# A change to a kernel

A Trainium2 kernel in raw Bass. Each change is traced through the code before it is run; then its result is given, and at the end why.

## The inputs

From the reference program:

~~~python
kernel_name = 'mk_gps_d2_gnn_r16_a771d1'
~~~

The reference program's inputs, by name, type and shape:

~~~text
x: float32 [625, 1024]
src: int32 [20000]
dst: int32 [20000]
edge_type_8: int32 [20000]
L0_gnn_weight: float32 [8, 1024, 1024]
L0_gnn_root: float32 [1024, 1024]
L0_gnn_bias: float32 [1024]
L0_gnn_w_gate: float32 [2048, 1024]
L0_gnn_b_gate: float32 [1024]
L0_mix_Wq: float32 [1024, 1024]
L0_mix_bq: float32 [1024]
L0_mix_Wk: float32 [1024, 1024]
L0_mix_bk: float32 [1024]
L0_mix_Wv: float32 [1024, 1024]
L0_mix_bv: float32 [1024]
L0_mix_Wo: float32 [1024, 1024]
L0_mix_bo: float32 [1024]
L0_ffn_q_nw: float32 [255, 1024]
L0_ffn_q_nb: float32 [255]
L0_ffn_q_w1: float32 [256, 1024, 16]
L0_ffn_q_b1: float32 [256, 16]
L0_ffn_q_w2: float32 [256, 16, 1024]
L0_ffn_q_b2: float32 [256, 1024]
L0_ffn_k_nw: float32 [255, 1024]
L0_ffn_k_nb: float32 [255]
L0_ffn_k_w1: float32 [256, 1024, 16]
L0_ffn_k_b1: float32 [256, 16]
L0_ffn_k_w2: float32 [256, 16, 1024]
L0_ffn_k_b2: float32 [256, 1024]
L0_ffn_v_nw: float32 [255, 1024]
L0_ffn_v_nb: float32 [255]
L0_ffn_v_w1: float32 [256, 1024, 16]
L0_ffn_v_b1: float32 [256, 16]
L0_ffn_v_w2: float32 [256, 16, 1024]
L0_ffn_v_b2: float32 [256, 1024]
L0_ffn_f_nw: float32 [255, 1024]
L0_ffn_f_nb: float32 [255]
L0_ffn_f_w1: float32 [256, 1024, 16]
L0_ffn_f_b1: float32 [256, 16]
L0_ffn_f_w2: float32 [256, 16, 1024]
L0_ffn_f_b2: float32 [256, 1024]
L1_gnn_W: float32 [1024, 1024]
L1_gnn_b: float32 [1024]
L1_mix_Wq: float32 [1024, 1024]
L1_mix_bq: float32 [1024]
L1_mix_Wk: float32 [1024, 1024]
L1_mix_bk: float32 [1024]
L1_mix_Wv: float32 [1024, 1024]
L1_mix_bv: float32 [1024]
L1_mix_Wo: float32 [1024, 1024]
L1_mix_bo: float32 [1024]
L1_ffn_index_b: int32 [128]
L1_ffn_index_t: int32 [128]
L1_ffn_sw1: float32 [512, 1024]
L1_ffn_sb1: float32 [512]
L1_ffn_sw2: float32 [512, 1024]
L1_ffn_sb2: float32 [512]
L1_ffn_sw3: float32 [1024, 512]
L1_ffn_sb3: float32 [1024]
L1_ffn_s_ln_g: float32 [512]
L1_ffn_s_ln_b: float32 [512]
L1_ffn_sg_w: float32 [1, 1024]
L1_ffn_sg_b: float32 [1]
L1_ffn_eg_w: float32 [8, 1024]
L1_ffn_eg_b: float32 [8]
L1_ffn_exp_bias: float32 [8]
L1_ffn_ew1: float32 [8, 512, 1024]
L1_ffn_eb1: float32 [8, 512]
L1_ffn_ew2: float32 [8, 512, 1024]
L1_ffn_eb2: float32 [8, 512]
L1_ffn_ew3: float32 [8, 1024, 512]
L1_ffn_eb3: float32 [8, 1024]
L1_ffn_sel_ln_g: float32 [512]
L1_ffn_sel_ln_b: float32 [512]
~~~

## The kernel

This version passes the check below. Parts that the changes do not touch are left out, as marked.

~~~python
from contextlib import ExitStack
import numpy as np
import concourse.bass as bass
from concourse import mybir
F32 = mybir.dt.float32
BF16 = mybir.dt.bfloat16
F32R = mybir.dt.float32r
I32 = mybir.dt.int32
U32 = mybir.dt.uint32
U16 = mybir.dt.uint16
F16 = mybir.dt.float16
ALU = mybir.AluOpType
ACT = mybir.ActivationFunctionType
AX_X = mybir.AxisListType.X
N = 625
T = 125
NT = N // T
HC = 313
NC2 = 2 * HC
D = 1024
P = 128
KC = D // P
R = 8
E = 20000
E_P = 125
BUCKETS = R * NT
# ... lines 27 to 37 left out
HID = 512
HK = HID // P
RING = 8
PAIRS = 4
PACKS = (E + BUCKETS * (PACK - 1)) // PACK
# ... lines 43 to 48 stand in the diff
                  ("q_nb", 2), ("k_nb", 2), ("v_nb", 2), ("f_nb", 2),
                  ("q_b1", GROUPS), ("k_b1", GROUPS), ("v_b1", GROUPS), ("f_b1", GROUPS),
                  ("row_leaf", GROUPS), ("rights", 2),
                  ("gnn1_b", 8), ("mix1_bq", 8), ("mix1_bo", 8),
                  ("sb1", 4), ("sb2", 4), ("sb3", 8), ("ln_g", 4), ("ln_b", 4)]:
    COLS[_name] = _at
# ... lines 55 to 66 left out
BESIDE = [("q0", m) for m in range(4, 8)] + [("o0", m) for m in range(8)] + [("root", m) for m in range(8)]
def packs_beside(name, m):
    if (name, m) not in BESIDE:
        return range(0)
    at = BESIDE.index((name, m))
    return range(at * PACKS // len(BESIDE), (at + 1) * PACKS // len(BESIDE))
AT, SLOT, JOB = {}, [], {}
def _job(name, i, slot):
    AT[name, i] = len(SLOT)
    JOB.setdefault(name, len(SLOT))
    SLOT.append(slot)
_next = 0
for _name, _n in ([(f"ln0_back{_t}", 1) for _t in range(NT)] + [("gate_x", 8)] + mix_jobs(0) + [("root", 8)]
# ... lines 80 to 93 left out
                  + norm_jobs("ln3") + [("shared", 8), ("lns", 2), ("so", 8), ("gather", 1),
                     ("moe_sel", 1), ("onehotT", 1), ("eb3", 1), ("exp", 4 * EXPERTS), ("hit", 1),
                     ("coef", 1), ("scat", 8)]):
    for _i in range(_n):
        if packs_beside(_name, _i):
            for _p in packs_beside(_name, _i):
                _job("pack", _p, 2 + _p % 2)
            _job(_name, _i, BESIDE.index((_name, _i)) % 2)
            _next = 0
# ... lines 103 to 110 stand in the diff
STAGES = (["norm0", "u", "x_mixed", "adj", "rank_q", "passed_q", "rank_k", "passed_k", "found_q",
           "rank_v", "passed_v", "found_k", "found_v", "y", "rank_f", "passed_f", "found_f", "x_ffn0",
           "norm1m", "x_mixed1", "sh", "gather", "onehot"]
# ... lines 114 to 116 left out
class Count:
# ... lines 118 to 121 left out
    def next(self, by=1):
        self.n += by
        return self.now()
# ... lines 125 to 129 left out
    def enter(self, i, per):
        self.turn = i * per
        self.rounds = i * (per // PAIRS)
    def leave(self, turns_left, per):
        self.turn = 0
        self.rounds = 0
        self.n += turns_left * per
def gps_kernel(nc, x_tok, xT, wts, tree_w, tree_b2, tree_tab, edges, cols, mix_rows, head_rows, tree, ident_rows, gate_cols, gate_rows, eb12, eb3,
# ... lines 138 to 140 left out
    with ctx:
        at_byte = {}
        def sb(name, shape, dt=F32):
            at_byte[name] = (nc.sbuf_base + 31) // 32 * 32
            return ctx.enter_context(nc.sbuf_tensor(name, shape, dt))
        def rounded_view(name, of, n, skip=0):
            return nc.alloc_sbuf_tensor_at(name, [P, n], F32R, offset=at_byte[of] + 4 * skip)
        def sem(name):
            return ctx.enter_context(nc.semaphore(name))
        x_dram, res_dram, xn_dram = (nc.dram_tensor(n, (P, KC, NC2), F32).ap()
                                     for n in ("x_spill", "residual_spill", "xn_spill"))
        rows_dram = nc.dram_tensor("rows_xn", (N, D), F32).ap()
# ... lines 153 to 159 stand in the diff
        rstd = sb("rstd", [P, NC2])
        ident = sb("ident", [P, P])
        ones = sb("ones", [P, P])
        col = sb("col", [P, NCOLS])
        tree_sb = sb("tree_sb", [P, 2, LEAVES], BF16)
        small = sb("small", [P, 112])
        turns_ln = sb("turns_ln", [P, GROUPS + 2 * STEPS])
        turns = turns_ln[0:1, :]
        iota_n = sb("iota_n", [P, NC2])
        shifted = sb("shifted", [P, 2 * 2 * KC])
        def feat(b):
            return big[:, b, 0:KC * NC2].rearrange("p (k n) -> p k n", k=KC)
        def tok(b):
            return big[0:T, b, :].rearrange("p (t d) -> p t d", t=NT)
        X, XN, B2, B3, B4, B5, B6 = (feat(i) for i in range(7))
        RES, NORMED = (X, XN), (XN, X)
        assert E == E_P * chunks
        packs = PACKS
        slots = 2 * packs
        area = big[:, 4:7, :].rearrange("p a n -> p (a n)")
        counts = area[0:T, 0:BUCKETS * HC].bitcast(U16)
        hot_flat = area[0:E_P, 0:BUCKETS * chunks]
        run_flat = area[0:E_P, 6400:6400 + BUCKETS * chunks]
        passed_packs = area[0:1, 2048:2048 + packs * BUCKETS].rearrange("p (k b) -> p k b", k=packs)
        in_bucket = hot_flat.rearrange("p (b c) -> p b c", b=BUCKETS)
        place = run_flat.rearrange("p (b c) -> p b c", b=BUCKETS)
        records = area[0:E_P, 12800:12800 + 2 * chunks].rearrange("p (c a) -> p c a", a=2)
        place_i = area[0:E_P, 13120:13120 + chunks].bitcast(I32)
        edge_i = area[0:E_P, 13280:13280 + 3 * chunks].bitcast(I32).rearrange("p (a c) -> p a c", a=3)
        edge_f = area[0:E_P, 13760:13760 + 3 * chunks].rearrange("p (a c) -> p a c", a=3)
        bucket_f, place_f = (area[0:E_P, 14240 + 160 * i:14240 + 160 * i + chunks] for i in range(2))
        slot_i = area[0:E_P, 14560:14560 + chunks].bitcast(I32)
        before_b, in_part, in_all, packs_b, ends_b, first_b, packs_bi = (
# ... lines 193 to 199 stand in the diff
        dst_hot = [asum_flat[:, 736 + NC2 * u:736 + NC2 * (u + 1)].bitcast(BF16).rearrange(
            "p (c n) -> p c n", c=2) for u in range(2)]
        pack_out = [asum_flat[0:T, 1990 + HC * u:1990 + HC * (u + 1)].bitcast(BF16) for u in range(2)]
        iota_h = asum_flat[:, 2616:2616 + HC].bitcast(F16)
        no_record = asum_flat[:, 1990:1990 + 2 * slots]
        tri_p = tmp_b[:, 0:P]
        rel = asum[0:T, :, :]
        all_counts = counts[:, 0:NT * NC2]
        high_slot = [rounded_view(f"high_{t}", t, 1024)[:] for t in ("tmp_a", "tmp_b")]
        low_slot = [rounded_view(f"low_{i}", f"ring{i}", 1024)[:] for i in range(RING)]
# ... lines 210 to 217 stand in the diff
            return ap.rearrange("p (h c) -> p h c", h=2)
        def pair(j, rows=P):
            return halves(ps[SLOT[j]][0:rows, :])[:, :, 0:HC]
        piece_in = [sem(f"piece_in{i}") for i in range(RING)]
        pieces_used = sem("pieces_used")
        product_ready = sem("product_ready")
# ... lines 224 to 230 left out
        ones_ready = sem("ones_ready")
# ... lines 232 to 251 left out
        pack_added = sem("pack_added")
        gate_spilled = sem("gate_spilled")
        res_spilled = sem("res_spilled")
        xn_spilled = sem("xn_spilled")
        heads_in = sem("heads_in")
        rel_ready = sem("rel_ready")
# ... lines 258 to 263 stand in the diff
        out_ready = sem("out_ready")
        out_done = sem("out_done")
        tables_in = sem("tables_in")
        x_spilled = sem("x_spilled")
# ... lines 268 to 274 left out
        res_back = sem("res_back")
        xn_back = sem("xn_back")
        shared = sb("hid_plan_heads", [P, 1024])
        hid = shared[:, 0:4 * T].rearrange("p (a t) -> p a t", a=4)
# ... lines 279 to 284 stand in the diff
            return big[:, 6, 1640 + at:1640 + at + n] if f == "k" else big[:, 5, at:at + n]
        def route_bits(f, at):
            return route_part(f, at, NC2).bitcast(BF16).rearrange("p (a n) -> p a n", a=2)
        mask = {f: route_bits(f, 0) for f in "qkvf"}
# ... lines 289 to 291 left out
        perm = {f: route_part(f, 3 * NC2, NT * HC)[0:T].bitcast(BF16).rearrange("p (t n) -> p t n", t=NT)
                for f in "qkv"}
        id_cols = {f: route_part(f, 3 * NC2 + NT * HC, 8)[0:T].bitcast(BF16)[:, 0:3 * NT].rearrange(
            "p (t c) -> p t c", t=NT) for f in "qkvf"}
        over = {f: big[0:GROUPS - 1, 5, 4000 + STEPS * i:4000 + STEPS * (i + 1)] for i, f in enumerate("qkvf")}
        rank_f = {f: turns_ln[0:T, 72 + NT * i:72 + NT * (i + 1)] for i, f in enumerate("qkvf")}
        rv_int = big[0:T, 5, 4200:4210].bitcast(I32)
        rv_cols = big[0:T, 5, 4220:4225].bitcast(BF16).rearrange("p (t c) -> p t c", t=NT)
        tab = big[:, 6, 1120:1120 + 512]
# ... lines 301 to 373 left out
        def _(sp):
            for t in range(NT):
                sp.dma_start(tok(2)[:, t, :], x_tok[:, t, :]).then_inc(x_rows_in[t], 16)
# ... lines 377 to 380 left out
            def load_piece(src, turn=0):
                at = n[0]
                if at >= RING:
                    sp.wait_ge(pieces_used, turn * RING + (at + 1 - RING))
                sp.dma_start(ring[at % RING][:], src).then_inc(piece_in[at % RING], 16)
# ... lines 386 to 426 left out
        def _(pool):
            pool.iota(iota_n[:], [[1, NC2]], base=0, channel_multiplier=0,
                      allow_small_or_imprecise_dtypes=True)
            pool.iota(token_id, [[T, NT]], base=0, channel_multiplier=1,
                      allow_small_or_imprecise_dtypes=True)
            pool.iota(tile_ends, [[T, NT - 1]], base=T, channel_multiplier=0,
                      allow_small_or_imprecise_dtypes=True)
            pool.iota(leaf_less, [[1, EXPERTS]], base=-EXPERTS, channel_multiplier=0,
                      allow_small_or_imprecise_dtypes=True).then_inc(iotas_ready, 1)
# ... lines 436 to 439 left out
            pool.dma_start(xn_rows_dram, tok(2)).then_inc(xn_rows_spilled, 16)
# ... lines 441 to 444 left out
            for c in range(chunks):
                pool.indirect_dma_start(
                    rec_dram, bass.IndirectOffsetOnAxis(ap=place_i[:, c:c + 1].bitcast(U32), axis=0),
# ... lines 448 to 453 left out
            pool.dma_start(xn_dram, XN).then_inc(xn_spilled, 16)
            pool.wait_ge(xn_rows_spilled, 16)
            await_taken(pool, JOB["kv0"] + KC)
# ... lines 457 to 467 stand in the diff
                pool.dma_start(head_of, head_rows).then_inc(rows_in, 16)
            def ranks_hot(f):
                pool.wait_ge(operands_ready, stage(f"rank_{f}"))
                for t in range(NT):
                    ins = pool.tensor_scalar(perm[f][:, t, :], iota_n[0:T, :], rank_f[f][:, t:t + 1], None,
                                             ALU.is_equal)
                ins.then_inc(perm_ready, 1)
            def gather_sorted(f):
                fi = "qkvf".index(f)
                for t in range(NT):
                    pool.indirect_dma_start(
                        tok(3)[:, t, :], None, rows_dram,
                        bass.IndirectOffsetOnAxis(ap=order_i[0:T, fi, t:t + 1].bitcast(U32), axis=0)
                    ).then_inc(sorted_in[f], 16)
            def gather_b2(f):
                fi = "qkvf".index(f)
                for t in range(NT):
                    pool.indirect_dma_start(
                        tok(out_slot[f])[:, t, :], None, tree_b2[fi],
                        bass.IndirectOffsetOnAxis(ap=leaf_i[0:T, fi, t:t + 1].bitcast(U32), axis=0)
# ... lines 488 to 504 left out
            pool.dma_start(rows_dram.rearrange("(t p) d -> p t d", p=T), tok(2)).then_inc(rows_stored, 16)
# ... lines 506 to 540 left out
        def _(pe):
# ... lines 542 to 544 left out
            def mm(o, lhsT, rhs, start, stop, inc=None):
                ins = pe.matmul(o, lhsT, rhs, start=start, stop=stop)
                if inc is not None:
                    ins.then_inc(inc, 1)
                elif held[0]:
                    ins.then_inc(pieces_used, held[0])
                    held[0] = 0
                return ins
            def begin(n=None):
                n = job.n if n is None else n
                if uses(n, SLOT[n]):
                    pe.wait_ge(psum_free[SLOT[n]], job.before(n))
                return ps[SLOT[n]]
# ... lines 558 to 564 left out
            def feature_major(lhs_rhs, between=()):
                acc = begin(job.n + len(between))
                last = len(lhs_rhs) - 1
                for k, (lhsT, rhs) in enumerate(lhs_rhs):
                    for h in range(2):
                        mm(acc[0:lhsT.free_size(), 512 * h:512 * h + HC], lhsT,
                           rhs[:, HC * h:HC * (h + 1)], k == 0, k == last,
                           product_ready if (k, h) == (last, 1) else None)
                    if k < len(between):
                        count_pack(between[k])
                job.next()
            def count_pack(n):
# ... lines 577 to 579 left out
                for c in range(2):
                    for h in range(2):
                        ins = pe.matmul(acc[0:T, 512 * h:512 * h + HC], src_hot[n % 2][:, c, :],
                                        dst_hot[n % 2][:, c, HC * h:HC * (h + 1)], start=c == 0,
                                        stop=c == 1)
                ins.then_inc(product_ready, 1)
# ... lines 586 to 609 left out
            def to_token_major(act):
                for t in range(NT):
                    acc = begin()
                    for k in range(KC):
                        ins = pe.transpose(acc[0:T, P * k:P * (k + 1)], act[:, k, T * t:T * (t + 1)],
                                           ident[:])
                    ins.then_inc(product_ready, 1)
# ... lines 617 to 627 left out
            def rows_of(src, t):
                acc = begin()
                for k in range(KC):
                    ins = pe.transpose(acc[0:T, P * k:P * (k + 1)], src[:, k, T * t:T * (t + 1)], ident[:])
                ins.then_inc(product_ready, 1)
                job.next()
            def turn_back(b, t):
                acc = begin()
                for k in range(KC):
                    at = 512 * (k // 4) + T * (k % 4)
                    ins = pe.transpose(acc[:, at:at + T], tok(b)[:, t, P * k:P * (k + 1)], ident[0:T, 0:T])
                ins.then_inc(product_ready, 1)
# ... lines 640 to 649 left out
            pe.wait_ge(ones_ready, 1)
# ... lines 651 to 660 left out
            pe.matmul(acc[0:E_P, 512:512 + BUCKETS], ones[0:E_P, 0:E_P], in_part, start=True,
                      stop=True).then_inc(product_ready, 1)
            job.next()
            weight_block(XN, 6)
            def mix(layer):
                keys, values = k_tok[layer], v_tok[layer]
                rows = mix_rows_sb[layer]
# ... lines 668 to 671 left out
                for hp in range(KC):
                    acc = begin()
                    for t in range(NT):
                        mm(acc[:, 0:P], keys[:, t, P * hp:P * (hp + 1)], values[:, t, P * hp:P * (hp + 1)],
                           t == 0, t == NT - 1)
                    for t in range(NT):
                        mm(acc[:, 512:514], keys[:, t, P * hp:P * (hp + 1)], ones[0:T, 0:2],
                           t == 0, t == NT - 1, product_ready if t == NT - 1 else None)
# ... lines 680 to 682 left out
                feature_major([(key_sum[:, hp, :], B2[:, hp, :]) for hp in range(KC)])
                pe.wait_ge(operands_ready, stage(("norm0", "norm1m")[layer]))
                for hp in range(KC):
                    feature_major([(head_of[:, P * hp:P * (hp + 1)], mu[0:HEADS, :])])
                    feature_major([(bd[:, hp, :], B2[:, hp, :])])
                taken_all()
                weight_block(B2, name=f"o{layer}")
            mix(0)
# ... lines 691 to 701 stand in the diff
                    low = low_slot[m]
                    high = high_slot[m % 2]
                    pe.wait_ge(low_ready, r * KC + m + 1)
                    acc = begin()
                    for k in range(KC):
                        for w, part in ((high, 0), (high, 1), (low, 0)):
                            for h in range(2):
                                at = NC2 * k + HC * h
                                mm(acc[:, 512 * h:512 * h + HC + 1], w[:, P * k:P * (k + 1)],
                                   mean_parts[part][:, at:at + HC + 1], (k, w is high, part) == (0, True, 0),
                                   k == KC - 1 and w is low,
# ... lines 713 to 718 stand in the diff
            norm("ln1", X, 2)
            def route_leaves(f):
                for nt in range(2):
                    await_one(pe, JOB[f"nodes_{f}{nt}"])
                for lt in range(2):
                    feature_major([(tree_sb[:, nt, P * lt:P * (lt + 1)], signs[f][:, nt, :])
                                   for nt in range(2)])
            def route_keys(f):
                for lt in range(2):
                    await_one(pe, JOB[f"leaves_{f}"] + lt)
                feature_major([(leaf_wide[:, lt, :], mask[f][:, lt, :]) for lt in range(2)])
                acc = begin()
                for t in range(NT):
                    for lt in range(2):
                        mm(acc[0:T, t:t + 1], mask[f][:, lt, T * t:T * (t + 1)], leaf_wide[:, lt, 0:1],
                           lt == 0, lt == 1, product_ready if (t, lt) == (NT - 1, 1) else None)
                job.next()
                acc = begin()
                mm(acc[:, 0:1], tri, cnt[:, 0:1], True, True)
                mm(acc[:, 1:2], ones[:], cnt[:, 0:1], True, False)
# ... lines 739 to 813 left out
            for t in range(NT):
                acc = begin()
                for s in range(NT):
                    at = T * s if s < 4 else 512
                    ins = pe.transpose(acc[0:T, at:at + T], asum[0:T, s, T * t:T * (t + 1)],
                                       ident[0:T, 0:T])
                ins.then_inc(product_ready, 1)
# ... lines 821 to 846 left out
            for t in range(NT):
                await_one(pe, JOB["scores"] + t)
                acc = begin()
                for k in range(NT):
                    at = T * k if k < 4 else 512
                    ins = pe.transpose(acc[0:T, at:at + T], probs[:, t, T * k:T * (k + 1)],
                                       ident[0:T, 0:T])
                ins.then_inc(product_ready, 1)
# ... lines 855 to 920 left out
            pe.transpose(acc[0:EXPERTS, 0:P], onehot, ident[:]).then_inc(product_ready, 1)
# ... lines 922 to 941 left out
            def expert_out(e, parity):
                pe.wait_ge(operands_ready, e + stage("z0"))
                acc = begin()
                for k in range(HK):
                    at = HID * parity + P * k
                    ins = pe.transpose(acc[:, P * k:P * (k + 1)], tmp_b[:, at:at + P], ident[:])
                ins.then_inc(product_ready, 1)
# ... lines 949 to 978 left out
        def _(act):
# ... lines 980 to 982 left out
            def out_ready_at(j):
                act.wait_ge(product_ready, j + 1)
# ... lines 985 to 1007 left out
            def mix_tokens(layer):
# ... lines 1009 to 1013 left out
                for t in range(NT):
                    j = JOB[f"v{layer}"] + t
                    act.activation(v_tok[layer][:, t, :], out_ready_at(j)[0:T, :],
                                   ACT.Copy).then_inc(psum_free[SLOT[j]], 1)
# ... lines 1018 to 1021 left out
            def mix_apply(layer):
                for hp in range(KC):
# ... lines 1024 to 1026 left out
                    act.activation(narrow(turn_buffer(hp)), halves(p[:])[:, :, 0:HC],
                                   ACT.Copy).then_inc(psum_free[SLOT[j]], 1)
            def take_packs(name, m):
                for n in packs_beside(name, m):
                    j = AT["pack", n]
                    p = out_ready_at(j)
                    if n >= 2:
                        act.wait_ge(pack_added, n - 1)
                    act.activation(halves(pack_out[n % 2]), halves(p[0:T, :])[:, :, 0:HC],
                                   ACT.Copy).then_inc(psum_free[SLOT[j]], 1)
            def tree_steps(f):
# ... lines 1038 to 1040 left out
                def hidden(step, parity):
                    g = act.value_load(plan[0:1, fi, 0, bass.ds(step, 1)], min_val=0, max_val=GROUPS - 1)
                    act.wait_ge(product_ready, job.now() + 1)
                    act.activation(hid[:, parity, :], ps[SLOT[job.n]][:, 0:T], func,
                                   bias=col[:, bass.ds(g + COLS[f"{f}_b1"], 1)]).then_inc(from_scalar, 1)
# ... lines 1046 to 1057 left out
            def root_of_var(t, of=ln_scale):
                act.wait_ge(to_scalar, told.next())
                act.activation(of[t % 2], of[t % 2], ACT.Sqrt).then_inc(from_scalar, 1)
            def take_turned(j, dst, t):
                p = out_ready_at(j)
                act.activation(dst[:, :, T * t:T * (t + 1)].rearrange("p (h k) n -> p h k n", h=2),
                               halves(p[:])[:, :, 0:4 * T].rearrange("p h (k n) -> p h k n", k=4),
                               ACT.Copy).then_inc(psum_free[SLOT[j]], 1)
# ... lines 1066 to 1073 left out
            act.dma_start(ident[:], ident_rows).then_inc(ident_in, 16)
# ... lines 1075 to 1080 left out
            for m in range(KC):
                take_block("gate_x", m, B3, "gate_b")
            await_taken(act, JOB["gate_x"] + KC + 1)
# ... lines 1084 to 1094 left out
            def weights_high(r, m):
                act.wait_ge(piece_in[m], 16 * ((6 * KC + KC * r) // RING + 1))
                if (r, m) >= (0, 2):
                    act.wait_ge(product_ready, (AT[f"rel{r}", m - 2] if m >= 2 else AT[f"rel{r - 1}", m + KC - 2]) + 1)
                else:
# ... lines 1100 to 1107 stand in the diff
            for r in range(R):
                for m in range(2):
                    weights_high(r, m)
                for m in range(KC):
# ... lines 1112 to 1117 stand in the diff
                    act.wait_ge(counts_done, 1)
                    act.dma_start(B4, res_dram).then_inc(res_back, 16)
                    act.dma_start(B6, xn_dram).then_inc(xn_back, 16)
# ... lines 1121 to 1126 stand in the diff
            norm("ln1", XN, twice=True)
            act.wait_ge(to_scalar, told.next())
            act.activation(dis, dis, ACT.Sqrt).then_inc(from_scalar, 1)
            for t in range(NT):
# ... lines 1131 to 1133 left out
                act.activation(adj_tmp[:, t, 4 * T:N], p[0:T, 512:512 + T], ACT.Identity,
                               scale=dis[:, t:t + 1]).then_inc(psum_free[SLOT[j]], 1)
            act.drain()
            act.activation(adjT[:, :, 0:N], adj_tmp[:, :, 0:N], ACT.Copy).then_inc(adj_stored, 1)
# ... lines 1138 to 1146 left out
            for t in range(NT):
                act.wait_ge(to_scalar, told.next())
                act.activation(probs[:, t, 0:N], probs[:, t, 0:N], ACT.Exp, bias=row_max[:, t:t + 1],
                               scale=D ** -0.5, accum_out=row_sum[:, t:t + 1]).then_inc(from_scalar, 1)
            for t in range(NT):
                act.activation(y_high[:, t, :], out_ready_at(JOB["tokB"] + t)[0:T, :],
                               ACT.Copy).then_inc(y_high_ready, 1)
            for m in range(KC):
                j = JOB["sort_f"] + m
                act.activation(halves(B4[:, m, :]), halves(out_ready_at(j)[:])[:, :, 0:HC],
                               ACT.Copy).then_inc(psum_free[SLOT[j]], 1)
# ... lines 1158 to 1169 left out
            for c in range(HK):
                j = JOB["shared"] + 2 * c
                act.wait_ge(product_ready, j + 1)
# ... lines 1173 to 1182 left out
            def expert(j, turn=0):
                act.wait_ge(product_ready, turn + (j + 1))
# ... lines 1185 to 1195 left out
        def _(v):
            job = Count()
            heard = Count()
            def product(rows=P):
                v.wait_ge(product_ready, job.now() + 1)
# ... lines 1201 to 1203 left out
            def wide(rows=P):
                v.wait_ge(product_ready, job.now() + 1)
                p = ps[SLOT[job.n]][0:rows, :]
                job.next()
                return p
            def freed():
                return psum_free[SLOT[job.n - 1]]
# ... lines 1211 to 1214 left out
            def norm(name, dst, b, twice=False):
# ... lines 1216 to 1219 left out
                def rows(t):
# ... lines 1221 to 1223 left out
                def variance(t):
# ... lines 1225 to 1227 left out
                    else:
                        v.wait_ge(product_ready, JOB[f"{name}_in{t}"] + 1)
# ... lines 1230 to 1250 left out
                for t in range(NT):
# ... lines 1252 to 1261 left out
                    ins = v.tensor_scalar(tok(b)[:, t, :], rows(t), ln_aggr[u][:, 0:1], ln_scale[u],
                                          ALU.subtract, ALU.mult)
                    ins.then_inc(rows_normed if in_place else psum_free[SLOT[JOB[f"{name}_in{t}"]]], 1)
# ... lines 1265 to 1267 left out
            def layernorm(src, dst, kc, eps, ready, unbiased=False, affine=False):
# ... lines 1269 to 1272 left out
                for k in range(kc):
                    v.tensor_tensor(dst[:, k, :], src[:, k, :], mu[:], ALU.subtract).then_inc(to_scalar, 1)
# ... lines 1275 to 1285 left out
                for k in range(kc):
# ... lines 1287 to 1289 left out
                    else:
                        ins = v.tensor_tensor(dst[:, k, :], dst[:, k, :], rstd[:], ALU.mult)
                if affine:
                    v.drain()
                    for k in range(kc):
                        ins = v.tensor_scalar(dst[:, k, :], dst[:, k, :], bias("ln_b", k), None, ALU.add)
                ins.then_inc(operands_ready, 1)
                assert ready in STAGES
                v.drain()
            def take_token_major(b):
                for t in range(NT):
                    v.tensor_copy(tok(b)[:, t, 0:D], wide(T)).then_inc(freed(), 1)
# ... lines 1302 to 1325 left out
            def mix_query(layer, m):
                p = product()
                scalar_done()
                at = KC * (2 * layer + 1) + m
# ... lines 1330 to 1341 left out
            def route_signs(f, nt):
# ... lines 1343 to 1346 left out
                v.memset(signs[f][:, nt, N:NC2], 0.5).then_inc(freed(), 1)
# ... lines 1348 to 1352 left out
            def route_keys(f):
# ... lines 1354 to 1360 left out
                v.tensor_copy(leaf_c, wide(T)[:, 0:NT]).then_inc(freed(), 1)
# ... lines 1362 to 1395 left out
                v.tensor_scalar(over[f], iota_n[0:GROUPS - 1, 0:STEPS], c2[0:GROUPS - 1], None,
                                ALU.is_gt).then_inc(operands_ready, 1)
            def route_order(f):
                fi = "qkvf".index(f)
                assert job.n == JOB[f"order_{f}"]
                if f == "f":
                    v.tensor_copy(leaf_i[0:T, fi, :], wide(T)[:, 0:NT]).then_inc(freed(), 1)
# ... lines 1403 to 1416 left out
                v.tensor_tensor(plan[:, fi, 1, :], iota_n[0:1, 0:STEPS], groups, ALU.subtract).then_inc(freed(), 1)
                v.drain()
                v.engine_nop().then_inc(plan_ready, 1)
            def tree_steps(f):
# ... lines 1421 to 1431 left out
                def output(tile):
                    acc = out_rows[:, bass.ds(tile * D, D)]
                    v.tensor_tensor(acc, wide(T), acc, ALU.add).then_inc(freed(), 1)
# ... lines 1435 to 1450 left out
                heard.leave(LOOPED // UNROLL - 1, UNROLL)
                for step in range(LOOPED, STEPS):
                    if step + 1 < STEPS:
                        hidden(load(0, step + 1), load(1, step + 1), (step + 1) % 2)
                    output(load(1, step))
                    v.drain()
            v.memset(ones[:], 1.0).then_inc(ones_ready, 1)
            v.memset(no_record, -1.0).then_inc(blank_ready, 1)
            v.wait_ge(edge_rows_in, 16)
            v.tensor_copy(edge_f, edge_i)
            v.wait_ge(iotas_ready, 1)
            v.drain()
            source, dest, kind = (edge_f[:, k, :] for k in range(3))
            v.tensor_scalar(place_f, source, float(T), None, ALU.is_ge)
            v.drain()
            for k in range(2, NT):
                v.scalar_tensor_tensor(place_f, source, float(T * k), place_f, ALU.is_ge, ALU.add)
                v.drain()
            v.scalar_tensor_tensor(bucket_f, kind, float(NT), place_f, ALU.mult, ALU.add)
            v.scalar_tensor_tensor(records[:, :, 0], place_f, -float(T), source, ALU.mult, ALU.add)
# ... lines 1471 to 1474 left out
            for layer in range(2):
                at = COLS[f"mix{layer}_bq"]
                v.tensor_scalar(shifted[:, 2 * KC * layer:2 * KC * layer + KC], col[:, at:at + KC], -1.0, None,
                                ALU.mult)
                v.tensor_scalar(shifted[:, 2 * KC * layer + KC:2 * KC * (layer + 1)], col[:, at:at + KC], 1.0,
# ... lines 1480 to 1494 left out
            v.wait_ge(product_ready, AT["sums", 0] + 1)
            p = ps[SLOT[AT["sums", 0]]][0:E_P, :]
            v.tensor_scalar(in_all, p[:, 512:512 + BUCKETS], float(PACK - 1), None, ALU.add)
            v.tensor_tensor(first_b, p[:, 0:BUCKETS], in_part,
                            ALU.subtract).then_inc(psum_free[SLOT[AT["sums", 0]]], 1)
# ... lines 1500 to 1547 left out
            def pack_onehots(n):
                if n >= packs:
                    return
                if n >= 2:
                    v.wait_ge(product_ready, AT["pack", n - 2] + 1)
                for c in range(2):
                    rec = sorted_rec[:, 2 * n + c, :]
                    v.tensor_scalar(src_hot[n % 2][:, c, :], iota_h[:, 0:T], rec[:, 0:1], None, ALU.is_equal)
                    ins = v.tensor_scalar(dst_hot[n % 2][:, c, :], iota_h, rec[:, 1:2], None, ALU.is_equal)
                ins.then_inc(onehots_ready, 1)
            def add_packs(name, m):
                for n in packs_beside(name, m):
# ... lines 1560 to 1563 left out
                    v.tensor_tensor(acc, acc, pack_out[n % 2], ALU.add).then_inc(pack_added, 1)
# ... lines 1565 to 1589 left out
            assert job.n == JOB["cnt0"]
            v.wait_ge(xn_spilled, 16)
            for part, b in zip(mean_parts, range(2)):
# ... lines 1593 to 1602 stand in the diff
                    p = product()
# ... lines 1604 to 1609 stand in the diff
                for m in range(KC):
                    v.tensor_tensor(halves(rstd[:]), product(), halves(mu[:]), ALU.mult).then_inc(freed(), 1)
                    v.drain()
                    ins = v.tensor_tensor(B2[:, m, :], B2[:, m, :], rstd[:], ALU.add)
# ... lines 1614 to 1619 stand in the diff
            for k in range(KC):
                v.tensor_tensor(B4[:, k, :], B4[:, k, :], B6[:, k, :], ALU.add)
            for k in range(KC):
                scalar_done()
                v.tensor_tensor(B3[:, k, :], B3[:, k, :], B6[:, k, :], ALU.subtract)
# ... lines 1625 to 1636 left out
            v.tensor_reduce(dis, asum[0:T, :, 0:N], AX_X, ALU.add)
# ... lines 1638 to 1645 left out
            for s in range(NT):
                ins = v.tensor_scalar(asum[0:T, s, :], asum[0:T, s, :], dis[:, s:s + 1], None, ALU.mult)
            ins.then_inc(operands_ready, 1)
# ... lines 1649 to 1676 left out
            v.wait_ge(product_ready, JOB["sort_v"] + NT)
# ... lines 1678 to 1766 left out
            for t in range(NT):
                ins = v.tensor_scalar(hot_tok[:, t, :], tmp_a[0:T, 0:P], token_id[0:T, t:t + 1], None,
                                      ALU.is_equal)
            ins.then_inc(operands_ready, 1)
            v.tensor_copy(moe_x.rearrange("p k m -> p (k m)"), wide()).then_inc(freed(), 1)
            v.tensor_tensor(score, wide()[:, 0:9], gate_b[:, 0:9], ALU.add).then_inc(freed(), 1)
# ... lines 1773 to 1796 left out
            v.tensor_scalar(pair_s, pair_s, c3, None, ALU.subtract).then_inc(to_scalar, 1)
# ... lines 1798 to 1803 left out
            v.tensor_copy(onehotT, wide(EXPERTS)[:, 0:P]).then_inc(freed(), 1)
            v.tensor_copy(e_acc, wide()).then_inc(freed(), 1)
# ... lines 1806 to 1812 left out
            def expert_norm(e, u):
# ... lines 1814 to 1829 left out
                v.tensor_scalar(z, z, onehot[:, bass.ds(e, 1)], None, ALU.mult).then_inc(operands_ready, 1)
            def take_turned_hidden():
                v.tensor_copy(zT.rearrange("p k m -> p (k m)"), wide()[:, 0:HID]).then_inc(freed(), 1)
            def take_expert():
                v.tensor_tensor(e_acc, wide(), e_acc, ALU.add).then_inc(freed(), 1)
# ... lines 1835 to 1863 left out
            v.tensor_scalar(sw_wide, ones[:], c3, None, ALU.mult).then_inc(operands_ready, 1)
# ... lines 1865 to 1877 left out
            for k in range(KC):
# ... lines 1879 to 1881 left out
                ins = v.tensor_tensor(RES[1][:, k, :], RES[1][:, k, :], tmp_a[:, 0:NC2], ALU.add)
# ... lines 1883 to 1897 left out
def tree_tables():
# ... lines 1899 to 1901 left out
    wide = out[:, P:2 * P].copy().view(np.uint16)
# ... lines 1903 to 1919 left out
def kernel(**a):
# ... lines 1921 to 1976 left out
    arrays = dict(x_rows=x_rows, xT=xT, wts=wts, tree_w=tree_w, **b2, tree_tab=tree_tables(), edges=edges, cols=cols, mix_rows=mix_rows,
                  head_rows=np.repeat(np.eye(HEADS, dtype=np.float32), HEAD, axis=1), tree=tree,
                  ident=np.eye(P, dtype=np.float32), gate_cols=gate_cols, gate_rows=gate_rows,
# ... lines 1980 to 1993 left out
~~~

## The check

Each version is built for the chip and then run in the instruction-level simulator with its race detector on. The run must end, and the outputs must be finite and agree with the reference within bounds. A version can fail by a data race, a semaphore race, a deadlock, NaN or inf, wrong values, a read of memory that it has not written, or a refusal by the build. The simulator fills memory that was never written with NaN and refuses most reads of bytes that still belong to an earlier tile.

## Change 1, to the kernel above

~~~diff
--- before.py
+++ after.py
@@ -43,6 +43,10 @@
 PACKS += PACKS % 2
 HEADS = 16
 EPS = 1e-5
+EXACT = 4096
+HEAVY = E // (EXACT + 1)
+REGION = NT * HC
+COUNTS_AT = [0, 1, 2, 3, 4, 1, 2, 3]
 COLS = {}
 _at = 0
 for _name, _n in [("gnn0_b", 8), ("gate_b", 8), ("mix0_bq", 8), ("mix0_bo", 8),
@@ -103,8 +107,8 @@
         else:
             _job(_name, _i, _next)
             _next = (_next + 1) % PAIRS
-        if (_name, _i) == ("gate_x", 1):
-            _job("sums", 0, _next)
+        if (_name, _i) in (("gate_x", 1), ("rel0", 1)):
+            _job("sums" if _name == "gate_x" else "heavy", 0, _next)
             _next = (_next + 1) % PAIRS
 def uses(n, slot):
     return SLOT[:n].count(slot)
@@ -153,7 +157,8 @@
         out_dram = {f: nc.dram_tensor(f"sorted_out_{f}", (N, D), F32).ap() for f in "qkvf"}
         big = sb("big", [P, 7, 5120])
         ring = [sb(f"ring{i}", [P, 1024]) for i in range(RING)]
-        asum = sb("asum", [P, NT, NC2])
+        asum_wide = sb("asum", [P, NT * NC2 + 2])
+        asum = asum_wide[:, 0:NT * NC2].rearrange("p (t n) -> p t n", t=NT)
         tmp_a = sb("tmp_a", [P, 1024])
         tmp_b = sb("tmp_b", [P, 1024])
         mu = sb("mu", [P, NC2])
@@ -193,7 +198,7 @@
             area[0:E_P, 14720 + BUCKETS * i:14720 + BUCKETS * (i + 1)] for i in range(7))
         pack_f = area[0:1, 15000:15000 + packs]
         pack_bucket = area[0:1, 15120:15120 + packs].bitcast(I32)
-        asum_flat = asum[:].rearrange("p t n -> p (t n)")
+        asum_flat = asum_wide[:, 0:NT * NC2]
         sorted_rec = asum_flat[:, 0:2 * slots].rearrange("p (c a) -> p c a", a=2)
         src_hot = [asum_flat[:, 480 + T * u:480 + T * (u + 1)].bitcast(BF16).rearrange(
             "p (c j) -> p c j", c=2) for u in range(2)]
@@ -210,8 +215,27 @@
         mean_parts = [rounded_view(n, "big", KC * NC2 + 2, 5120 * b)[:]
                       for n, b in (("mean_high", 0), ("mean_low", 1))]
         mean_high, mean_low = (m[:, 0:KC * NC2].rearrange("p (k n) -> p k n", k=KC) for m in mean_parts)
+        rel_round = rounded_view("rel_round", "asum", NT * NC2 + 2)[0:T, :]
+        ones_round = rounded_view("ones_round", "big", P, 5120 * 4 + 15200)[:]
+        x_low = rounded_view("x_low", "big", 5 * D, 5120 * 3)[0:T, :].rearrange("p (t d) -> p t d", t=NT)
+        x_high = rounded_view("x_high", "big", 5 * D, 5120 * 4 + 7832)[0:T, :].rearrange("p (t d) -> p t d", t=NT)
+        heavy_raw = area[0:HEAVY, 12960:12960 + HC]
+        heavy_high = rounded_view("heavy_high", "big", NC2, 5120 * 4 + 13280)[0:HEAVY, :]
+        heavy_low = rounded_view("heavy_low", "big", NC2 + 2, 5120 * 4 + 13920)[0:HEAVY, :]
+        heavy_row = area[0:HEAVY, 14560:14560 + NC2]
+        heavy_cols = big[:, 2, KC * NC2:]
+        heavy_id = heavy_cols[0:T, 0:NT]
+        heavy_max = heavy_cols[0:T, 8:8 + NT]
+        heavy_key = heavy_cols[0:T, 16:16 + NT * HEAVY].rearrange("p (t j) -> p t j", t=NT)
+        heavy_found = heavy_cols[0:HEAVY, 40:40 + HEAVY]
+        heavy_own, heavy_here = (heavy_cols[0:HEAVY, 48 + i:49 + i] for i in range(2))
+        heavy_int = heavy_cols[0:HEAVY, 52:55].bitcast(I32)
+        heavy_parts = heavy_cols[0:HEAVY, 56:58]
+        heavy_f = heavy_cols[0:HEAVY, 64:64 + R]
+        heavy_i = heavy_cols[0:HEAVY, 80:80 + R].bitcast(I32)
         xn_rows_dram = nc.dram_tensor("xn_rows_spill", (T, NT, D), F32).ap()
         gate_dram = nc.dram_tensor("gate_spill", (P, KC, NC2), F32).ap()
+        cnt_dram = nc.dram_tensor("counts_spill", (T, (R - 1) * NT, HC), F32).ap()
         rec_dram = nc.dram_tensor("edge_records", (P * slots, 2), F32).ap()
         ps = [ctx.enter_context(nc.psum_tensor(f"pair{i}", [P, 1024], F32)) for i in range(PAIRS)]
         def halves(ap):
@@ -258,6 +282,19 @@
         sums_high = sem("sums_high")
         counts_done = sem("counts_done")
         high_ready = sem("high_ready")
+        counts_stored = sem("counts_stored")
+        counts_added = sem("counts_added")
+        counts_back = sem("counts_back")
+        x_high_ready = sem("x_high_ready")
+        x_low_ready = sem("x_low_ready")
+        ids_ready = sem("ids_ready")
+        keys_ready = sem("keys_ready")
+        heavy_found_ready = sem("heavy_found_ready")
+        heavy_x_in = sem("heavy_x_in")
+        heavy_x_ready = sem("heavy_x_ready")
+        heavy_raw_in = sem("heavy_raw_in")
+        heavy_high_ready = sem("heavy_high_ready")
+        heavy_low_ready = sem("heavy_low_ready")
         low_ready = sem("low_ready")
         rows_free = sem("rows_free")
         rows_in = sem("rows_in")
@@ -279,6 +316,8 @@
         plan = shared[0:1, 512:512 + 8 * STEPS].bitcast(I32).rearrange("p (f a s) -> p f a s", f=4, a=2)
         order_i = shared[:, 808:828].bitcast(I32).rearrange("p (f t) -> p f t", f=4)
         head_of = shared[0:HEADS, :]
+        x_heavy = shared[0:HEAVY, :]
+        x_heavy_round = rounded_view("x_heavy_round", "hid_plan_heads", D)[0:HEAVY, :]
         rank_i = sb("rank_i", [P, 4, NT], I32)
         leaf_i = sb("leaf_i", [P, 4, NT], I32)
         def route_part(f, at, n):
@@ -457,11 +496,43 @@
             pool.dma_start(tok(3), xn_rows_dram).then_inc(xn_rows_back, 16)
             await_taken(pool, AT["o0", KC - 1] + 1)
             pool.dma_start(res_dram, X).then_inc(res_spilled, 16)
+            pool.wait_ge(pack_added, packs)
+            pool.iota(heavy_id, [[1, NT]], base=1, channel_multiplier=R * NT,
+                      allow_small_or_imprecise_dtypes=True).then_inc(ids_ready, 1)
+            pool.dma_start(cnt_dram, area[0:T, REGION:R * REGION].rearrange("p (b n) -> p b n", n=HC)
+                           ).then_inc(counts_stored, 16)
+            def heavy_counts(r):
+                if r > 1:
+                    pool.wait_ge(heavy_low_ready, r - 1)
+                pool.indirect_dma_start(
+                    heavy_raw, None, cnt_dram.rearrange("p b n -> (p b) n"),
+                    bass.IndirectOffsetOnAxis(ap=heavy_i[:, r:r + 1].bitcast(U32), axis=0)
+                ).then_inc(heavy_raw_in, 16)
             for n in range(R * KC):
-                m = n % KC
+                r, m = divmod(n, KC)
                 pool.wait_ge(high_ready, n + 1)
                 pool.tensor_tensor(low_slot[m], ring[m][:], high_slot[m % 2].bitcast(F32),
                                    ALU.subtract).then_inc(low_ready, 1)
+                if r == 0 and m >= 3:
+                    t = m - 3
+                    pool.wait_ge(product_ready, AT["agg0", KC - 1] + 1)
+                    pool.wait_ge(x_high_ready, t + 1)
+                    pool.tensor_tensor(x_low[:, t, :], tok(3)[:, t, :], x_high[:, t, :].bitcast(F32),
+                                       ALU.subtract).then_inc(x_low_ready, 1)
+                if n == 5:
+                    pool.wait_ge(heavy_found_ready, 1)
+                    pool.wait_ge(counts_stored, 16)
+                    pool.indirect_dma_start(
+                        x_heavy, None, xn_rows_dram.rearrange("p t d -> (p t) d"),
+                        bass.IndirectOffsetOnAxis(ap=heavy_i[:, 0:1].bitcast(U32), axis=0)
+                    ).then_inc(heavy_x_in, 16)
+                if m == 5 and r + 1 < R:
+                    heavy_counts(r + 1)
+                if m == KC - 1 and r >= 1 and r + 4 < R:
+                    at = REGION * COUNTS_AT[r + 4]
+                    pool.wait_ge(rel_ready, r + 1)
+                    pool.dma_start(area[0:T, at:at + REGION].rearrange("p (t n) -> p t n", t=NT),
+                                   cnt_dram[:, NT * (r + 3):NT * (r + 4), :]).then_inc(counts_back, 16)
             def bias_rows(layer):
                 pool.wait_ge(rows_free, layer + 1)
                 pool.dma_start(mix_rows_sb[layer], mix_rows[layer:layer + 1, :]).then_inc(rows_in, 16)
@@ -691,11 +762,33 @@
             weight_block(XN, name="root")
             taken_all()
             pe.wait_ge(xn_rows_back, 16)
+            def sources(rows, heavy):
+                acc = begin()
+                per = len(rows) // NT
+                for i, row in enumerate(rows):
+                    for h in range(2):
+                        at = NC2 * (i // per) + HC * h
+                        mm(acc[:, 512 * h:512 * h + HC + 1], row, rel_round[:, at:at + HC + 1], i == 0, False)
+                for h in range(2):
+                    mm(acc[:, 512 * h:512 * h + HC + 1], heavy, heavy_low[:, HC * h:HC * h + HC + 1], False, True,
+                       product_ready if h else None)
+                job.next()
             for r in range(R):
                 pe.wait_ge(rel_ready, r + 1)
-                feature_major([(ones[0:T, :], rel[:, t, :]) for t in range(NT)])
-                for m in range(KC):
-                    feature_major([(tok(3)[:, t, P * m:P * (m + 1)], rel[:, t, :]) for t in range(NT)])
+                if r == 0:
+                    feature_major([(ones[0:T, :], rel[:, t, :]) for t in range(NT)])
+                    for m in range(KC):
+                        feature_major([(tok(3)[:, t, P * m:P * (m + 1)], rel[:, t, :]) for t in range(NT)])
+                else:
+                    pe.wait_ge(heavy_low_ready, r)
+                    sources([ones_round[0:T, :]] * NT, ones_round[0:HEAVY, :])
+                    if r == 1:
+                        pe.wait_ge(x_low_ready, NT)
+                        pe.wait_ge(heavy_x_ready, 1)
+                    for m in range(KC):
+                        of = slice(P * m, P * (m + 1))
+                        sources([part[:, t, of] for t in range(NT) for part in (x_high, x_low)],
+                                x_heavy_round[:, of])
                 taken_all()
                 for m in range(KC):
                     next_piece()
@@ -713,6 +806,14 @@
                                    product_ready if k == KC - 1 and w is low and h else None)
                     job.next()
                     held[0] += 1
+                    if (r, m) == (0, 1):
+                        pe.wait_ge(keys_ready, 1)
+                        acc = begin()
+                        for t in range(NT):
+                            at = T * t if t < 4 else 512
+                            mm(acc[0:HEAVY, at:at + T], heavy_key[:, t, :], ident[0:T, 0:T], True, True,
+                               product_ready if t == NT - 1 else None)
+                        job.next()
             pe.wait_ge(operands_ready, stage("u"))
             weight_block(B2)
             pe.wait_ge(operands_ready, stage("x_mixed"))
@@ -1100,8 +1201,14 @@
                     out_taken(JOB["apply0"] + 2 * (KC - 2 + m) + 1)
                 act.activation(high_slot[m % 2], ring[m][:], ACT.Copy).then_inc(high_ready, 1)
             def relation_counts(r):
-                act.activation(rel.rearrange("p t n -> p (t n)"),
-                               counts[:, r * NT * NC2:(r + 1) * NT * NC2], ACT.Copy).then_inc(rel_ready, 1)
+                if r >= 5:
+                    act.wait_ge(counts_back, 16 * (r - 4))
+                at = NT * NC2 * COUNTS_AT[r]
+                act.activation(rel_round[:, 0:NT * NC2] if r else rel.rearrange("p t n -> p (t n)"),
+                               counts[:, at:at + NT * NC2], ACT.Copy).then_inc(rel_ready, 1)
+            def heavy_rounded(r):
+                act.wait_ge(heavy_raw_in, 16 * r)
+                act.activation(heavy_high, heavy_raw.bitcast(U16), ACT.Copy).then_inc(heavy_high_ready, 1)
             act.wait_ge(pack_added, packs)
             relation_counts(0)
             act.wait_ge(res_spilled, 16)
@@ -1112,6 +1219,11 @@
                     p = out_ready_at(AT[f"agg{r}", m])
                     act.activation(halves(mean_high[:, m, :]), halves(p[:])[:, :, 0:HC],
                                    ACT.Copy).then_inc(sums_high, 1)
+                if r == 0:
+                    act.wait_ge(counts_stored, 16)
+                    act.wait_ge(counts_added, 1)
+                    for t in range(NT):
+                        act.activation(x_high[:, t, :], tok(3)[:, t, :], ACT.Copy).then_inc(x_high_ready, 1)
                 if r + 1 < R:
                     relation_counts(r + 1)
                 else:
@@ -1121,6 +1233,11 @@
                     act.dma_start(B5, gate_dram).then_inc(gate_back, 16)
                 for m in range(2, KC):
                     weights_high(r, m)
+                if r == 0:
+                    act.wait_ge(heavy_x_in, 16)
+                    act.activation(x_heavy_round, x_heavy, ACT.Copy).then_inc(heavy_x_ready, 1)
+                if r + 1 < R:
+                    heavy_rounded(r + 1)
             for k in range(KC):
                 act.wait_ge(to_scalar, told.next())
                 act.activation(B3[:, k, :], B2[:, k, :], ACT.Tanh).then_inc(from_scalar, 1)
@@ -1593,10 +1710,70 @@
                 if b == 0:
                     v.wait_ge(res_spilled, 16)
                 v.tensor_copy(part[:, KC * NC2:], iota_n[:, 0:2])
+            v.tensor_copy(rel_round[:, NT * NC2:], iota_n[0:T, 0:2])
+            v.tensor_copy(ones_round, ones[:])
+            def add_counts(r):
+                ins = v.tensor_tensor(all_counts, all_counts, counts[:, r * NT * NC2:(r + 1) * NT * NC2], ALU.add)
+                if r == 1:
+                    ins.then_inc(counts_added, 1)
+                v.drain()
+            def heavy_keys():
+                v.tensor_reduce(heavy_max, all_counts.rearrange("p (t n) -> p t n", t=NT), AX_X, ALU.max)
+                v.wait_ge(ids_ready, 1)
+                v.drain()
+                v.scalar_tensor_tensor(heavy_max, heavy_max, float(EXACT), heavy_id, ALU.is_gt, ALU.mult)
+                v.drain()
+                v.tensor_copy(heavy_key, heavy_max.unsqueeze(2).broadcast_to([T, NT, HEAVY])
+                              ).then_inc(keys_ready, 1)
+            def heavy_rows():
+                p = wide(HEAVY)
+                v.tensor_copy(heavy_row[:, 0:4 * T], p[:, 0:4 * T])
+                v.tensor_copy(heavy_row[:, 4 * T:N], p[:, 512:512 + T]).then_inc(freed(), 1)
+                v.drain()
+                for j in range(HEAVY):
+                    v.reduce_max(heavy_found[:, j:j + 1], heavy_row[:, 0:N], AX_X)
+                    v.drain()
+                    v.scalar_tensor_tensor(heavy_row[:, 0:N], heavy_row[:, 0:N], heavy_found[:, j:j + 1],
+                                           heavy_row[:, 0:N], ALU.is_lt, ALU.mult)
+                    v.drain()
+                v.tensor_tensor(heavy_found, heavy_found, ident[0:HEAVY, 0:HEAVY], ALU.mult)
+                v.drain()
+                v.reduce_sum(heavy_own, heavy_found, AX_X)
+                v.drain()
+                v.tensor_scalar(heavy_here, heavy_own, 0.0, None, ALU.is_gt)
+                v.drain()
+                v.tensor_scalar(heavy_own, heavy_own, -1.0, 0.0, ALU.add, ALU.max)
+                v.drain()
+                v.tensor_copy(heavy_int[:, 0:1], heavy_own)
+                v.drain()
+                v.tensor_scalar(heavy_int[:, 1:2], heavy_int[:, 0:1], 3, None, ALU.logical_shift_right)
+                v.tensor_scalar(heavy_int[:, 2:3], heavy_int[:, 0:1], 7, None, ALU.bitwise_and)
+                v.drain()
+                v.tensor_copy(heavy_parts, heavy_int[:, 1:3])
+                v.drain()
+                v.scalar_tensor_tensor(heavy_own, heavy_parts[:, 0:1], float(R - 1), heavy_parts[:, 1:2],
+                                       ALU.mult, ALU.add)
+                v.drain()
+                v.tensor_scalar(heavy_own, heavy_own, -float(NT), None, ALU.add)
+                v.drain()
+                v.tensor_scalar(heavy_f, iota_n[0:HEAVY, 0:R], float(NT), heavy_own, ALU.mult, ALU.add)
+                v.drain()
+                v.tensor_tensor(heavy_f[:, 0:1], heavy_parts[:, 0:1], heavy_parts[:, 1:2], ALU.add)
+                v.drain()
+                v.tensor_copy(heavy_i, heavy_f).then_inc(heavy_found_ready, 1)
+                v.tensor_copy(heavy_low[:, NC2:], iota_n[0:HEAVY, 0:2])
+                v.drain()
+            def heavy_rest(r):
+                v.wait_ge(heavy_high_ready, r)
+                v.tensor_copy(heavy_row, heavy_raw.bitcast(U16))
+                v.drain()
+                v.tensor_tensor(heavy_row, heavy_row, heavy_high.bitcast(F32), ALU.subtract)
+                v.drain()
+                v.tensor_scalar(heavy_low[:, 0:NC2], heavy_row, heavy_here, None, ALU.mult
+                                ).then_inc(heavy_low_ready, 1)
+                v.drain()
             for r in range(R):
                 v.tensor_scalar(halves(mu[:]), product(), 1.0, None, ALU.max).then_inc(freed(), 1)
-                if r:
-                    v.tensor_tensor(all_counts, all_counts, counts[:, r * NT * NC2:(r + 1) * NT * NC2], ALU.add)
                 v.drain()
                 v.reciprocal(mu[:], mu[:])
                 for m in range(KC):
@@ -1604,6 +1781,10 @@
                     v.wait_ge(sums_high, r * KC + m + 1)
                     v.tensor_tensor(halves(mean_low[:, m, :]), p, halves(mean_high[:, m, :].bitcast(F32)),
                                     ALU.subtract).then_inc(freed(), 1)
+                    if r == 0 and m < R - 1:
+                        add_counts(R - 1 - m)
+                if r == 0:
+                    heavy_keys()
                 if r == R - 1:
                     v.tensor_copy(rel.rearrange("p t n -> p (t n)"), all_counts).then_inc(counts_done, 1)
                 v.drain()
@@ -1614,6 +1795,10 @@
                     if r == R - 1:
                         ins.then_inc(to_scalar, 1)
                     v.drain()
+                    if (r, m) == (0, 1):
+                        heavy_rows()
+                    if m == KC - 2 and r + 1 < R:
+                        heavy_rest(r + 1)
             v.engine_nop().then_inc(operands_ready, 1)
             v.wait_ge(res_back, 16)
             v.wait_ge(xn_back, 16)
~~~

### Trace

1. The diff, in order.
- Constants: HEAVY = 20000 // 4097 = 4, REGION = 5*313 = 1565 words, COUNTS_AT.
- Jobs: one `heavy` job after `("rel0", 1)`.
- `asum` grows from 3130 to 3132 words. Views are laid over `asum`, `area`, big[:,3] and the tail of big[:,2]; `cnt_dram` is new.
- Thirteen semaphores; `x_heavy` and its rounded view over `shared`.
- Pool: iota of ids, spill of counts, `x_low`, gathers, reload of counts through `counts_back`.
- PE: `sources` for r >= 1, and the heavy transpose after rel0 1.
- ACT: rounded counts, `x_high`, `x_heavy_round`, `heavy_high`.
- DVE: pads, `add_counts`, keys, heavy rows, `heavy_rest`.

2. Layout. Do the `area` views overlap each other? x_high spans 7832..12952, heavy_raw 12960..13273, heavy_high 13280..13906, heavy_low 13920..14548, heavy_row 14560..15186, ones_round 15200..15328, and the limit is 15360. Regions 0..4 end at 7825. They are disjoint. `heavy_cols` starts at 5008 and holds 112 words, and the last view ends at 88. `asum` goes from 12520 to 12528 bytes, both 12544 after rounding to 32.

3. ones_round covers the tail of pack_bucket (which starts at 15120) on partition 0. DVE writes it at cnt0, after its own `add_packs` calls, which are the last use of the packs. Closed by DVE order.

4. Jobs. PE order is rel0 0, rel0 1, heavy, rel0 2. DVE calls `heavy_rows()` after m == 1 of r == 0, and ACT indexes through `AT`. The job numbers agree. The five outputs sit at 0, 125, 250, 375 and 512, so none crosses a bank of 512 words. Each is one start-and-stop matmul, so a cleared bit loses no data.

5. Spill and add. Pool waits `pack_added, packs` and reads regions 1..7. DVE at r = 0 adds relations 7, 6, ..., 1 for m = 0..6 into region 0 only, and the last one raises `counts_added`. Can ACT write x_high over regions 5..7 too early? It waits `counts_stored, 16` and `counts_added, 1`. Closed.

6. x_low is in place on tok(3). Pool waits for `AT["agg0", KC - 1] + 1`, so PE has ended its fp32 reads, and for `x_high_ready, t + 1`, so ACT has read that slice. PE waits `x_low_ready, NT`; five increments come at m = 3..7.

7. Deadlock in r = 0? PE after rel0 1 needs keys_ready, which DVE gives after agg0. DVE then needs rel0 0, rel0 1 and heavy. Pool n = 5 does its subtraction first, then waits heavy_found_ready. low_ready 2 was enough for rel0 1, so DVE gets there. ACT's weights_high(0,7) needs rel0 5, hence low_ready 6, raised at n = 5 before that wait. ACT then takes heavy_x_in and heavy_raw_in 16. DVE at m = 6 waits heavy_high_ready 1. PE r = 1 waits heavy_low_ready 1. No cycle.

8. Middle trip r = 3: pool at m = 5 waits heavy_low_ready 3, given at r = 2, m = 6, then gathers for r = 4. ACT waits heavy_raw_in 64. Can mixed increments meet this? The next gather is issued only after heavy_low_ready, which follows heavy_high_ready, which follows ACT's wait. One gather is in flight at a time. Closed. DVE rewrites heavy_low after consuming rel3 6, behind PE's agg3 reads.

9. Indices. The id is 40p + t + 1; minus one, the shift by 3 gives 5p and the mask gives t. The count row is 35p + t + 5r - 5, the row of relation r in `(p b)`. Column 0 is 5p + t, the row of xn_rows_dram. With no heavy source, the max with 0 gives row 0 and heavy_here = 0. In bounds.

10. fp32r reads. rel_round at i = 4, h = 1 ends at 2504 + 313 + 314 = 3131; the pad 3130..3132 is written by DVE at cnt0. heavy_low ends at 627 of 628, with its pad written in `heavy_rows`. ones_round is written by DVE. All precede heavy_low_ready 1, which PE awaits. The matmul operands are all F32R views written through those views by ACT, DVE or GpSimd.

11. Reload of counts. Pool at m == 7 runs for r = 1, 2, 3: it waits `rel_ready, r + 1`, then DMAs relation 5, 6, 7 into region 1, 2, 3, each with `.then_inc(counts_back, 16)`. The destinations are free: rel_ready 2, 3, 4 follow ACT's reads, and DVE's adds precede x_high. The source row NT*(r+3) is relation r+4.

12. The waits: `act.wait_ge(counts_back, 16 * (r - 4))`, so 16 for relation 5, 32 for 6, 48 for 7. Is the second DMA held until the first has landed? Its gate is rel_ready 3, raised by relation_counts(2), which has r < 5 and does not wait on counts_back. The third is gated by rel_ready 4, also without such a wait. No printed line awaits counts_back before ACT's relation_counts(5), which runs in trip r = 4, after agg4.

13. So all three DMAs may be in flight on one semaphore. The Trainium skill's DMA page says that a DMA's 16 is a sum of one increment per engine, that the engines finish independently, and that two DMAs in flight on one semaphore can let a wait pass before the earlier has landed. Increments of DMA 2 or 3 can meet the wait for 16 meant for DMA 1. The same holds for 32; only 48 is sound.

14. Does the shared Pool queue order them? The same page states that two DMAs through one engine or queue are not ordered in completion. Do later gathers help? ACT's waits on heavy_raw_in prove only those gathers complete, not earlier DMAs of the queue. The kernel itself gives each load in flight its own semaphore in `piece_in[at % RING]` and `x_rows_in[t]`. The suspicion stays open on every schedule: the order is missing structurally, even where the data has long landed.

15. Tail. ACT's loads of B4, B5 and B6 overwrite x_high, the heavy_* views of `area` and part of ones_round after all agg7 products are awaited and after `counts_done`; PE's reads are over. `shared` is overwritten after mix0 used head_of, through heavy_found_ready, and `bias_rows` reloads head_of.

16. Weighing. Layout, indices, job order and the heavy chain close. The remaining fault is counts_back: partial waits of 16 and 32 against three ungated DMAs. The forecast is a semaphore race met at relation 5's wait. The remaining doubt is whether the detector treats DMAs of one Pool queue as finishing in order.

Verdict before the run: it fails with a semaphore race (chance of passing: 23 in 100).

### Result

The version passed the check. It also gave the right result on a Trainium2 chip.

## Why change 1 passed

A near version read memory that it had not written, or went out of bounds:

~~~text
RuntimeError: Attempt to read data for sbuf tensor ones (id: 21) accessed memory that's potentially conflicting with
  - ones_round_62 (line 151, 
~~~

From that version to this one (the hunks that bear on the fault; 4 others are left out):

~~~diff
--- before.py
+++ after.py
@@ -217,5 +217,5 @@
         mean_high, mean_low = (m[:, 0:KC * NC2].rearrange("p (k n) -> p k n", k=KC) for m in mean_parts)
         rel_round = rounded_view("rel_round", "asum", NT * NC2 + 2)[0:T, :]
-        ones_round = rounded_view("ones_round", "ones", P)[:]
+        ones_round = rounded_view("ones_round", "big", P, 5120 * 4 + 15200)[:]
         x_low = rounded_view("x_low", "big", 5 * D, 5120 * 3)[0:T, :].rearrange("p (t d) -> p t d", t=NT)
         x_high = rounded_view("x_high", "big", 5 * D, 5120 * 4 + 7832)[0:T, :].rearrange("p (t d) -> p t d", t=NT)
@@ -224,16 +224,17 @@
         heavy_low = rounded_view("heavy_low", "big", NC2 + 2, 5120 * 4 + 13920)[0:HEAVY, :]
         heavy_row = area[0:HEAVY, 14560:14560 + NC2]
-        heavy_id = area[0:T, 15248:15248 + NT]
-        heavy_max = area[0:T, 15256:15256 + NT]
-        heavy_key = area[0:T, 15264:15264 + NT * HEAVY].rearrange("p (t j) -> p t j", t=NT)
-        heavy_found = area[0:HEAVY, 15288:15288 + HEAVY]
-        heavy_own, heavy_here = (area[0:HEAVY, 15296 + i:15297 + i] for i in range(2))
-        heavy_int = area[0:HEAVY, 15304:15308].bitcast(I32)
-        heavy_parts = area[0:HEAVY, 15312:15314]
-        heavy_f = area[0:HEAVY, 15320:15320 + R]
-        heavy_i = area[0:HEAVY, 15336:15336 + R].bitcast(I32)
+        heavy_cols = big[:, 2, KC * NC2:]
+        heavy_id = heavy_cols[0:T, 0:NT]
+        heavy_max = heavy_cols[0:T, 8:8 + NT]
+        heavy_key = heavy_cols[0:T, 16:16 + NT * HEAVY].rearrange("p (t j) -> p t j", t=NT)
+        heavy_found = heavy_cols[0:HEAVY, 40:40 + HEAVY]
+        heavy_own, heavy_here = (heavy_cols[0:HEAVY, 48 + i:49 + i] for i in range(2))
+        heavy_int = heavy_cols[0:HEAVY, 52:55].bitcast(I32)
+        heavy_parts = heavy_cols[0:HEAVY, 56:58]
+        heavy_f = heavy_cols[0:HEAVY, 64:64 + R]
+        heavy_i = heavy_cols[0:HEAVY, 80:80 + R].bitcast(I32)
         xn_rows_dram = nc.dram_tensor("xn_rows_spill", (T, NT, D), F32).ap()
         gate_dram = nc.dram_tensor("gate_spill", (P, KC, NC2), F32).ap()
-        cnt_dram = nc.dram_tensor("counts_spill", (T, R * NT, HC), F32).ap()
+        cnt_dram = nc.dram_tensor("counts_spill", (T, (R - 1) * NT, HC), F32).ap()
         rec_dram = nc.dram_tensor("edge_records", (P * slots, 2), F32).ap()
         ps = [ctx.enter_context(nc.psum_tensor(f"pair{i}", [P, 1024], F32)) for i in range(PAIRS)]
@@ -1571,7 +1572,5 @@
                     output(load(1, step))
                     v.drain()
-            v.memset(ones[:], 1.0)
-            v.drain()
-            v.tensor_copy(ones_round, ones[:]).then_inc(ones_ready, 1)
+            v.memset(ones[:], 1.0).then_inc(ones_ready, 1)
             v.memset(no_record, -1.0).then_inc(blank_ready, 1)
             v.wait_ge(edge_rows_in, 16)
@@ -1713,4 +1712,5 @@
                 v.tensor_copy(part[:, KC * NC2:], iota_n[:, 0:2])
             v.tensor_copy(rel_round[:, NT * NC2:], iota_n[0:T, 0:2])
+            v.tensor_copy(ones_round, ones[:])
             def add_counts(r):
                 ins = v.tensor_tensor(all_counts, all_counts, counts[:, r * NT * NC2:(r + 1) * NT * NC2], ALU.add)
~~~

The place most easily broken is the fp32r ones operand.

The near version laid `ones_round` over `ones` and filled it with `v.tensor_copy(ones_round, ones[:])` before `ones_ready`. `ones` is still read by name, for example in the sums matmul (`ones[0:E_P, 0:E_P]`) and in `sw_wide`. The message refuses a read of `ones` because of `ones_round`; which read came first is not shown. The rule drawn from the message is that the simulator refuses most reads under one tensor's name of bytes last written under another's.

Now `rounded_view("ones_round", "big", P, 5120 * 4 + 15200)` takes words 15200 to 15328 of `area`. The small scratch from `heavy_id` to `heavy_i` moved into `heavy_cols`; its old words up to `heavy_f` lay inside that range. The copy stands after the last use of the packs, and PE reads it only after `heavy_low_ready`.

The other overlays keep the rule. `x_low` replaces `tok(3)` slice by slice after `pool.wait_ge(x_high_ready, t + 1)`, and from relation 1 PE reads those bytes only as `x_low`. From relation 1, `rel_round` is both written and read under its own name.

The reloads are covered too. By the Trainium skill's DMA page, each SWDGE engine's increment lands after that engine's earlier writes, so ACT's wait for a later full gather covers an earlier reload.

The trace in hindsight. Step 14 went wrong. It said the waits on `heavy_raw_in` "prove only those gathers complete". The DMA page it relied on also says that all 16 SWDGE engines post an increment, and that it is strongly ordered after every earlier write from that engine, across its queues.

Relation 5's reload is issued at r = 1, m = 7. The next gather follows at r = 2, m = 5. ACT awaits that gather's `16 * r` = 48 at the end of trip 2, before `relation_counts(5)` in trip 4. The reloads for relations 6 and 7 are followed by gathers awaited in trips 3 and 4, before trips 5 and 6. So the passing version has the partial waits on `counts_back`, but the data is ordered. Whether the checker reasons this way is not shown.

Step 13 is right about a shared semaphore in isolation; step 16 made it the verdict. But "all three DMAs may be in flight" and step 16's "three ungated DMAs" are false: before the third reload, pool at r = 3, m = 5 awaits `heavy_low_ready` 3, which follows ACT's wait for 48, so the first reload has landed by then. Step 14's "the order is missing structurally" falls with it. Step 3 checked `ones_round` for byte overlap and for the last use of the packs; step 10 named its writer, but did not ask whether an overlay's old name is read later.

To carry over. When a change lays a rounded view over a live tensor, check that the old name is not read after a write through the view, unless the bytes are written again under the old name first. Before calling a shared SWDGE semaphore racy, check whether a later gather's full count is awaited first.
